# A change to a kernel

A Trainium2 kernel in raw Bass. Each change is traced through the code before it is run; then its result is given, and at the end why.

## The inputs

From the reference program:

~~~python
kernel_name = 'mk_decoder_postln_d1_seqx_r2_2adac8'
~~~

The reference program's inputs, by name, type and shape:

~~~text
x: float32 [16, 224, 512]
ctx_1024: float32 [16, 750, 512]
L0_attn_ln_gamma: float32 [512]
L0_attn_ln_beta: float32 [512]
L0_attn_w_qkv: float32 [512, 3072]
L0_attn_w_out: float32 [1024, 512]
L0_attn_log_temp: float32 [1]
L0_xattn_Wq: float32 [512, 512]
L0_xattn_bq: float32 [512]
L0_xattn_Wk: float32 [512, 512]
L0_xattn_bk: float32 [512]
L0_xattn_Wv: float32 [512, 512]
L0_xattn_bv: float32 [512]
L0_xattn_We: float32 [512, 512]
L0_xattn_be: float32 [512]
L0_ffn_ln1_weight: float32 [512]
L0_ffn_ln1_bias: float32 [512]
L0_ffn_ln2_weight: float32 [512]
L0_ffn_ln2_bias: float32 [512]
L0_ffn_qkv_weight: float32 [768, 512]
L0_ffn_proj_weight: float32 [512, 512]
L0_ffn_router_weight: float32 [512, 8]
L0_ffn_moe_w1: float32 [8, 512, 1024]
L0_ffn_moe_w2: float32 [8, 1024, 512]
~~~

## The kernel

This version passes the check below. Parts that the changes do not touch are left out, as marked.

~~~python
import math
from contextlib import ExitStack, contextmanager
import concourse.bass as bass
from concourse import mybir
F32 = mybir.dt.float32
BF16 = mybir.dt.bfloat16
I32 = mybir.dt.int32
U32 = mybir.dt.uint32
I16 = mybir.dt.int16
I8 = mybir.dt.int8
ALU = mybir.AluOpType
ACT = mybir.ActivationFunctionType
AX = mybir.AxisListType
RMAX = bass.bass_isa.ReduceOp.max
# ... lines 15 to 17 left out
P = 128
NB, NS, D = 16, 224, 512
T = NB * NS
TT = T // P
KC = D // P
H1, DH1 = 16, 64
IN1 = H1 * DH1
# ... lines 25 to 30 left out
LG = 4
FLOOR = -0.5 + 2.0 ** -17
# ... lines 33 to 35 left out
def phase(nc, prefix, *names):
# ... lines 37 to 41 left out
            def _(pool):
                for s in sems:
                    pool.sem_clear(s)
class Chain:
    def __init__(self, eng, sem, base=0):
        self.eng, self.sem, self.base, self.n = eng, sem, base, 0
    def link(self, ins):
        ins.then_inc(self.sem, 1)
        self.n += 1
        self.eng.wait_ge(self.sem, self.base + self.n)
def pot_scale(nc, ch, m, s, inv, t):
    v = nc.vector
    ch.link(v.tensor_scalar(t[:, 0:1], m, 1e-8, None, ALU.max))
    ch.link(v.tensor_scalar(t[:, 1:2].bitcast(I32), t[:, 0:1].bitcast(I32), 0x7F800000, None, ALU.bitwise_and))
    ch.link(v.tensor_scalar(t[:, 2:3], t[:, 1:2], 127.0 / 64.0, t[:, 0:1], ALU.mult, ALU.is_lt))
    ch.link(v.tensor_scalar(t[:, 3:4], t[:, 1:2], 1.0 / 64.0, None, ALU.mult))
    ch.link(v.tensor_scalar(s, t[:, 2:3], 1.0, t[:, 3:4], ALU.add, ALU.mult))
    ch.link(v.reciprocal(inv, s))
def decoder_kernel(nc, a, out):
    V, S, G, PE = nc.vector, nc.scalar, nc.gpsimd, nc.tensor
    ctx = ExitStack()
    with ctx:
# ... lines 64 to 69 left out
        def sb(name, shape, dt=F32, st=ctx, side="low"):
# ... lines 71 to 92 left out
        fence_sem = ctx.enter_context(nc.semaphore("fence"))
        def fence(eng):
            eng.sem_inc(fence_sem)
        x_d = a["x"].rearrange("b n d -> (b n) d")
# ... lines 97 to 101 left out
        identb = own("identb", [P, P], BF16)
        ones = own("ones", [P, P])
        E, FF = 8, 1024
        CAP = math.ceil(T * 2 / E * 1.25)
        SLOTS = E * CAP
        xs_d = scratch("rows_by_slot", (SLOTS, D))
        sc = own("scales", [P, 64])
        t8 = own("scale_steps", [P, 8])
        part = own("part_max", [P, 64])
# ... lines 111 to 113 left out
        psum = ps("psum", [P, 8, D])
        names = {}
        def col(name):
            i = names.setdefault(name, len(names))
            return sc[:, i:i + 1]
        with phase(nc, "const", "zero", "id", "ch") as (zero, idn, ch), nc.Block() as block:
            @block.gpsimd
            def _(pool):
                G.memset(ident[:, :], 0.0).then_inc(zero, 1)
                G.memset(ones[:, :], 1.0)
                pool.wait_ge(zero, 1)
                G.affine_select(out=ident[:, :], in_=ident[:, :], compare_op=ALU.not_equal, fill=1.0, base=0,
                                pattern=[[-1, P]], channel_multiplier=1).then_inc(idn, 1)
            @block.vector
            def _(dve):
                dve.wait_ge(idn, 1)
                V.tensor_copy(identb[:, :], ident[:, :])
                V.memset(sc[:, :], 0.0).then_inc(ch, 1)
                V.memset(part[:, :], 0.0)
                dve.wait_ge(ch, 1)
                V.memset(col("eps"), EPS)
        def scale_of(name, partials):
            with phase(nc, "sc" + name, "red", "all", "ch") as (red_done, all_done, chs), nc.Block() as block:
                @block.vector
                def _(dve):
                    V.tensor_reduce(red[:, 0:1], partials, axis=AX.X, op=ALU.max).then_inc(red_done, 1)
                    dve.wait_ge(all_done, 1)
                    pot_scale(nc, Chain(dve, chs), red[:, 1:2], col("s_" + name), col("i_" + name), t8)
                @block.gpsimd
                def _(pool):
                    pool.wait_ge(red_done, 1)
                    G.partition_all_reduce(red[:, 1:2], red[:, 0:1], P, RMAX).then_inc(all_done, 1)
        def absolute_scale(name, partials, unit):
            with phase(nc, "ab" + name, "red", "all", "ch") as (red_done, all_done, chs), nc.Block() as block:
                @block.vector
                def _(dve):
                    V.tensor_reduce(red[:, 0:1], partials, axis=AX.X, op=ALU.max).then_inc(red_done, 1)
# ... lines 151 to 158 left out
                def _(pool):
                    pool.wait_ge(red_done, 1)
                    G.partition_all_reduce(red[:, 1:2], red[:, 0:1], P, RMAX).then_inc(all_done, 1)
# ... lines 162 to 164 left out
                def _(dve):
                    ch = Chain(dve, chs)
                    ch.link(V.tensor_copy(col(name), factors[0]))
                    for f in factors[1:]:
                        ch.link(V.tensor_scalar(col(name), col(name), f, None, ALU.mult))
        def statistics(eng, rows, stat, sts, chs, var_done, std_done):
# ... lines 171 to 182 left out
        def inverse_deviations(dve, stat, chs, var_done, std_done):
            V.tensor_copy(stat[:, :, 0], stat[:, :, 7]).then_inc(var_done, 1)
            dve.wait_ge(std_done, 1)
# ... lines 186 to 188 left out
            ch.link(V.tensor_scalar(stat[:, :, 4], stat[:, :, 7], col("eps"), -0.5, ALU.add, ALU.mult))
# ... lines 190 to 192 left out
        def deviations(act, stat, var_done, std_done):
            act.wait_ge(var_done, 1)
            S.activation(stat[:, :, 1], stat[:, :, 0], ACT.Sqrt, bias=col("eps"), scale=1.0).then_inc(std_done, 1)
        def ln_stats(prefix, rows, stat):
            with phase(nc, prefix, "st", "ch", "var", "std") as (sts, chs, var_done, std_done), nc.Block() as block:
                @block.vector
                def _(dve):
                    statistics(dve, rows, stat, sts, chs, var_done, std_done)
                @block.scalar
                def _(act):
                    deviations(act, stat, var_done, std_done)
        def normalised(prefix, rows, stat, then=None, measured=False):
            per = 1 if then is None else 1 + then.steps
            with phase(nc, prefix, "st", "ch", "var", "std") as (sts, chs, var_done, std_done), nc.Block() as block:
                @block.vector
                def _(dve):
                    if not measured:
                        statistics(dve, rows, stat, sts, chs, var_done, std_done)
                    with dve.Fori(0, TT // LG) as i:
                        ch = Chain(dve, chs, i * per + (0 if measured else 6))
                        tiles = [rows[:, bass.ts(i * LG + q, 1), :].rearrange("p a d -> p (a d)") for q in range(LG)]
                        for q, tile in enumerate(tiles):
                            at = stat[:, bass.ts(i * LG + q, 1), :].rearrange("p a d -> p (a d)")
                            done = V.tensor_scalar(tile, tile, at[:, 6:7], at[:, 2:3], ALU.subtract, ALU.mult)
                        ch.link(done)
                        if then is not None:
                            then(dve, ch, i, tiles)
                        assert ch.n == per
                @block.scalar
                def _(act):
                    if not measured:
                        deviations(act, stat, var_done, std_done)
        L1 = ExitStack()
        open_arena("arena_1", SBUF, L1)
# ... lines 227 to 283 stand in the diff
                    ch.link(V.tensor_copy(n, ni))
                    ch.link(V.scalar_tensor_tensor(r, n, -0.693359375, x, ALU.mult, ALU.add))
                    ch.link(V.scalar_tensor_tensor(r, n, 2.12194440e-4, r, ALU.mult, ALU.add))
                    ch.link(V.tensor_scalar(p, r, 1.0 / 5040, 1.0 / 720, ALU.mult, ALU.add))
                    for c in (1.0 / 120, 1.0 / 24, 1.0 / 6, 0.5, 1.0, 1.0):
                        ch.link(V.tensor_scalar(p, p, r, c, ALU.mult, ALU.add))
                    ch.link(V.tensor_scalar(t8[:, 1:2], n, 127.0, 8388608.0, ALU.add, ALU.mult))
                    ch.link(V.tensor_copy(t8[:, 2:3].bitcast(I32), t8[:, 1:2]))
                    ch.link(V.tensor_scalar(p, p, t8[:, 2:3], 4096.0, ALU.mult, ALU.mult))
                    ch.link(V.tensor_copy(ni, p))
                    ch.link(V.tensor_copy(t8[:, 3:4], ni))
# ... lines 295 to 377 stand in the diff
            NPAIR = H1 // 2
            PIECES = ((0, 2), (2, 4), (4, 6), (6, NBLK))
            UN = 2 * len(PIECES)
            lv = sb("qk_levels", [P, 2, 2, D], I16, st)
            dmx = sb("dots_max_by_pair_and_batch", [P, NPAIR * NB], F32, st)
            def piece(m):
                p, i = divmod(m, UN)
                return p + (NPAIR if i >= len(PIECES) else 0), PIECES[i % len(PIECES)]
            def in_order(products_of, dots_of):
                for m in range(UN):
                    products_of(m)
                for p in range(NPAIR):
                    for i in range(UN):
                        if p + 1 < NPAIR:
                            products_of((p + 1) * UN + i)
                        for b in range(i * NB // UN, (i + 1) * NB // UN):
                            dots_of(p, b)
            with phase(nc, "qd", "mm", "lv", "mv", "dm", "mt", "cl") as (mm_done, lv_ready, moved, d_mm, max_taken, cleared), nc.Block() as block:
                @block.tensor
                def _(pe):
                    def products_of(m):
                        oc, (lo, hi) = piece(m)
                        if m >= 2:
                            pe.wait_ge(lv_ready, m - 1)
                        for k in range(KC):
                            for j in range(lo, hi):
                                last = PE.matmul(psum[:, 2 * (m % 2) + j - lo, :], qkvw_q[:, k, oc * P:(oc + 1) * P], hT[:, k, j * D:(j + 1) * D],
                                                 start=(k == 0), stop=(k == KC - 1))
                        last.then_inc(mm_done, 1)
                    def dots_of(p, b):
                        d = p * NB + b
                        if b == 0:
                            pe.wait_ge(moved, p * UN + UN)
                        if d >= 2:
                            pe.wait_ge(max_taken, d - 1)
# ... lines 413 to 421 left out
                def _(dve):
                    def products_of(m):
                        oc, (lo, hi) = piece(m)
                        dve.wait_ge(mm_done, m + 1)
                        if m >= 2:
                            dve.wait_ge(moved, m - 1)
                        V.tensor_scalar(lv[:, m % 2, 0:hi - lo, :], psum[:, 2 * (m % 2):2 * (m % 2) + hi - lo, :], col("off_qkv"), col("c_qkv"),
                                        ALU.add, ALU.mult).then_inc(lv_ready, 1)
                    def dots_of(p, b):
# ... lines 431 to 433 left out
                        V.tensor_reduce(dmx[0:HALF, d:d + 1], psum[0:HALF, at:at + 2, 0:2 * NS], axis=AX.XY, op=ALU.max,
                                        apply_absolute_value=True).then_inc(max_taken, 1)
# ... lines 436 to 439 left out
                def _(act):
                    for m in range(NPAIR * UN):
                        oc, (lo, hi) = piece(m)
                        act.wait_ge(lv_ready, m + 1)
                        S.copy(qk[:, oc, lo * D:hi * D], lv[:, m % 2, 0:hi - lo, :].rearrange("p a n -> p (a n)")).then_inc(moved, 1)
# ... lines 445 to 448 left out
            with phase(nc, "vq", "mm", "lv", "vr", "lf", "s0", "s1") as (mm_done, lv_ready, v_ready, lv_free, st0, st1), nc.Block() as block:
                stored = (st0, st1)
                @block.tensor
                def _(pe):
                    with pe.Fori(0, 2 * NB // 2) as pair:
                        i = pair * 2
                        for u in range(2):
# ... lines 456 to 461 left out
                            last.then_inc(mm_done, 1)
                @block.vector
                def _(dve):
                    dve.sem_inc(lv_ready, 2)
                    with dve.Fori(0, 2 * NB // 2) as pair:
                        i = pair * 2
                        for u in range(2):
                            dve.wait_ge(mm_done, i + u + 1)
# ... lines 470 to 484 left out
                def _(sp):
                    with sp.Fori(0, 2 * NB // 2) as pair:
                        i = pair * 2
                        for u in range(2):
                            sp.wait_ge(lv_free, i + u + 3)
                            sp.dma_start(v_d[bass.ds(i + u, 1)].rearrange("a p n -> p (a n)"), vb[:, u, :]).then_inc(stored[u], 16)
                    for s in stored:
                        sp.wait_ge(s, 16 * (NB + 1))
# ... lines 493 to 512 left out
            def _(dve):
                ch = Chain(dve, chs)
                ch.link(V.tensor_scalar(col("minus_s_d"), col("s_d"), -1.0, None, ALU.mult))
                ch.link(V.tensor_scalar(col("minus_c_d"), col("c_d"), -1.0, None, ALU.mult))
                ch.link(V.tensor_scalar(col("below"), col("c_d"), -0.5, 0.5 - LOW, ALU.mult, ALU.add))
                ch.link(V.tensor_scalar(col("lowest"), col("s_d"), -LOW, None, ALU.mult))
        with ExitStack() as st:
# ... lines 520 to 525 left out
            with phase(nc, "dq", "g0", "g1", "us", "mm", "fr", "ch", "lv", "ac", "ex", "rs", "s0", "s1") as (
# ... lines 527 to 542 left out
                def _(dve):
                    dve.sem_inc(bank_free, 2)
                    with dve.Fori(0, NB // 2) as pair:
                        i = pair * 2
                        for u in range(2):
                            dve.wait_ge(stored[u], pair * 16 + 16)
                            for hg in range(NG):
# ... lines 550 to 554 left out
                                raw = group_psum(hg).rearrange("p h (a n) -> p h a n", a=2)
# ... lines 556 to 566 left out
                def _(act):
                    act.sem_inc(exp_done, 2)
                    with act.Fori(0, NB // 2) as pair:
                        i = pair * 2
                        for u in range(2):
                            for hg in range(NG):
# ... lines 573 to 575 left out
                                for j in range(2 * HG):
                                    h = hg * HG + j // 2
                                    last = S.activation(junk[:, hg % 2, j, :], d8[:, u, h, (j % 2) * NS:(j % 2 + 1) * NS], ACT.Exp,
                                                        bias=col("lowest")[0:HALF], scale=col("minus_s_d")[0:HALF],
# ... lines 580 to 610 left out
            def _(dve):
                ch = Chain(dve, chs)
                ch.link(V.reciprocal(ra[:, :, :], rsum[:, :, :]))
                ch.link(V.memset(part[:, :], 0.0))
                ch.link(V.tensor_reduce(part[0:HALF, 0:1], ra[:, :, :], axis=AX.XY, op=ALU.max))
# ... lines 616 to 618 left out
            def _(dve):
                V.tensor_scalar(ra[:, :, :], ra[:, :, :], col("i_a")[0:HALF], None, ALU.mult)
                V.memset(col("minus_aoff"), -AOFF)
        OT = ExitStack()
        oT = sb("out_ints_T", [P, IN1 // P, T], F32, OT, "high")
        with ExitStack() as st:
# ... lines 625 to 642 left out
            with phase(nc, "av", "l0", "l1", "sm", "ex", "ab", "tr", "at", "pv", "kp") as (
# ... lines 644 to 648 left out
                def _(sp):
                    with sp.Fori(0, NB // 2) as pair:
                        for u in range(2):
# ... lines 652 to 655 left out
                            sp.dma_start(d8[:, u, :, :].rearrange("p h n -> p (h n)"),
                                         d_d[bass.ds(b, 1)].rearrange("a p n -> p (a n)")).then_inc(loaded[u], 16)
                            sp.dma_start(vb[:, u, :, :], v_d[bass.ds(b * 2, 2)].rearrange("a p n -> p a n")).then_inc(loaded[u], 16)
                @block.scalar
                def _(act):
                    def keep(b, pr):
                        n = b * NP + pr
                        act.wait_ge(pv_done, n + 1 + 2 * NP)
                        S.copy(oT[:, pr, bass.ts(b, NS)], psum[:, 4 + pr % 4, 0:NS]).then_inc(kept, 1)
                    def body(b, u, first):
                        act.wait_ge(loaded[u], load_count(b, u))
                        for pr in range(NP):
                            n = b * NP + pr
                            act.wait_ge(a_ready, n + 1)
                            S.activation(e[:, pr % 2, :, :], d8[:, u, 2 * pr:2 * pr + 2, :], ACT.Exp, bias=col("lowest")[0:HALF],
                                         scale=col("minus_s_d")[0:HALF]).then_inc(exp_done, 1)
                            if not (first and pr < KEEP):
                                keep(b if pr >= KEEP else b - 1, (pr - KEEP) % NP)
                    act.sem_inc(kept, 4)
                    act.sem_inc(exp_done, 2 * NP)
# ... lines 676 to 679 left out
                def _(dve):
                    def move(b, pr):
                        n = b * NP + pr
                        dve.wait_ge(tr_ready, n + 1)
                        dve.wait_ge(pv_done, n + 2 * NP - 1)
                        V.tensor_scalar(moved_to(pr), moved_psum(pr), col("minus_aoff")[0:HALF], None, ALU.add).then_inc(aT_ready, 1)
                    def body(b, u, first):
                        fence(dve)
                        V.tensor_copy(ra_b[:, u, :], ra[:, bass.ts(b, 1), :].rearrange("p a n -> p (a n)")).then_inc(small, 1)
                        dve.wait_ge(small, b + 1)
                        for pr in range(NP):
                            n = b * NP + pr
                            dve.wait_ge(exp_done, n + 1 + 2 * NP)
                            if not (first and pr < 2):
                                dve.wait_ge(tr_ready, n - 1)
# ... lines 695 to 702 left out
                    dve.sem_inc(a_ready, 2)
# ... lines 704 to 706 left out
                def _(pe):
# ... lines 708 to 717 left out
                    def body(b, u, first):
                        pe.wait_ge(loaded[u], load_count(b, u))
                        for pr in range(NP):
# ... lines 721 to 723 left out
                                pe.wait_ge(aT_ready, n - 1)
                            for j in range(2):
                                for mt in range(2):
                                    for half in range(2):
                                        at = j * 2 * NS + mt * NS + half * HALF
                                        last = PE.transpose(psum[0:HALF, pr % 2, :].bitcast(BF16)[:, at:at + HALF],
                                                            ab[:, pr % 2, j, half * NS + mt * HALF:half * NS + (mt + 1) * HALF],
                                                            identb[0:HALF, 0:HALF])
                            last.then_inc(tr_ready, 1)
                            if not (first and pr < 1):
                                values(b if pr >= 1 else b - 1, u if pr >= 1 else 1 - u, (pr - 1) % NP)
                    pe.sem_inc(pv_done, 2 * NP)
                    loop1(pe, body)
                    values(NB - 1, (NB - 1) % 2, NP - 1)
        with phase(nc, "om", "ch") as (chs,), nc.Block() as block:
            @block.vector
            def _(dve):
                for k in range(IN1 // P):
                    V.tensor_reduce(part[:, k:k + 1], oT[:, k, :], axis=AX.X, op=ALU.max, apply_absolute_value=True)
# ... lines 743 to 749 stand in the diff
                @block.vector
                def _(dve):
                    def largest(c):
                        dve.wait_ge(mm_done, c + 1)
                        V.tensor_reduce(part[:, c:c + 1], psum[:, c % 2 * LG:(c % 2 + 1) * LG, :], axis=AX.XY, op=ALU.max,
                                        apply_absolute_value=True).then_inc(max_taken, 1)
                    for c in range(NCH1):
                        rows = slice(c * LG * P, (c + 1) * LG * P)
                        if c >= 1:
                            dve.wait_ge(oq_ready, c)
                        V.tensor_scalar(lv[:, :, :], oT[:, :, rows], col("off_o"), col("c_o"), ALU.add, ALU.mult).then_inc(levelled, 1)
                        dve.wait_ge(levelled, c + 1)
                        V.tensor_copy(oq[:, :, rows], lv[:, :, :]).then_inc(oq_ready, 1)
                        if c >= 1:
                            largest(c - 1)
                    largest(NCH1 - 1)
                @block.tensor
                def _(pe):
                    for c in range(NCH1):
                        pe.wait_ge(oq_ready, c + 1)
                        if c >= 2:
                            pe.wait_ge(max_taken, c - 1)
                        for t in range(LG):
                            n = c * LG + t
                            for k in range(IN1 // P):
                                last = PE.matmul(psum[:, c % 2 * LG + t, :], oq[:, k, n * P:(n + 1) * P], outw_q[:, k, :],
                                                 start=(k == 0), stop=(k == IN1 // P - 1))
                        last.then_inc(mm_done, 1)
# ... lines 778 to 780 left out
        with ExitStack() as st:
            X = sb("x_rows", [P, TT, D], F32, st)
            ylv = sb("y_levels", [P, LG, D], I16, st)
            stat = sb("ln_stat", [P, TT, 8], F32, st)
            pieces = sb("ln_parts_of_rows", [P, TT, 6], F32, st)
            with phase(nc, "yl", "mm", "yr", "ch", "var", "std", "rdy", "nrm", "o", *[f"x{i}" for i in range(NCH1)]) as (
                    mm_done, y_read, chs, var_done, std_done, scale_ready, normed, rows_out, *x_in), nc.Block() as block:
                def chunk(i):
                    return slice(i * LG, (i + 1) * LG)
# ... lines 790 to 792 left out
                def _(sp):
                    for i in range(NCH1):
                        sp.dma_start(X[:, chunk(i), :], rows_of_x(x_d, i)).then_inc(x_in[i], 16)
                    for i in range(NCH1):
                        sp.wait_ge(normed, i + 1)
                        sp.dma_start(rows_of_x(x1_d, i), X[:, chunk(i), :]).then_inc(rows_out, 16)
                    sp.wait_ge(rows_out, 16 * NCH1)
                @block.tensor
                def _(pe):
                    for n in range(TT):
                        if n >= 8:
                            pe.wait_ge(y_read, n - 7)
                        for k in range(IN1 // P):
                            last = PE.matmul(psum[:, n % 8, :], oq[:, k, n * P:(n + 1) * P], outw_q[:, k, :],
                                             start=(k == 0), stop=(k == IN1 // P - 1))
                        last.then_inc(mm_done, 1)
                @block.vector
                def _(dve):
                    ch = Chain(dve, chs)
                    def scales(i):
                        at = stat[:, chunk(i), :]
                        dve.wait_ge(std_done, i + 1)
# ... lines 815 to 818 left out
                        V.scalar_tensor_tensor(at[:, :, 5], at[:, :, 6], -1.0, at[:, :, 2], ALU.mult, ALU.mult).then_inc(scale_ready, 1)
                    for i in range(NCH1):
                        tiles = range(i * LG, (i + 1) * LG)
                        for t in tiles:
                            dve.wait_ge(mm_done, t + 1)
                            V.tensor_scalar(ylv[:, t % LG, :], psum[:, t % 8, :], col("off_y"), col("c_y"), ALU.add, ALU.mult).then_inc(y_read, 1)
                        dve.wait_ge(y_read, (i + 1) * LG)
                        dve.wait_ge(x_in[i], 16)
# ... lines 827 to 835 left out
                        V.tensor_scalar(stat[:, chunk(i), 4], stat[:, chunk(i), 7], col("eps"), -0.5, ALU.add, ALU.mult).then_inc(var_done, 1)
                        if i >= 1:
                            scales(i - 1)
                    dve.wait_ge(var_done, NCH1)
                    scales(NCH1 - 1)
                @block.scalar
                def _(act):
                    def normalise(i):
                        act.wait_ge(scale_ready, i + 1)
# ... lines 845 to 868 left out
        bias = sb("bias_qk_by_partition", [P, 2, NG2], F32, L2)
# ... lines 870 to 878 left out
        inv = sb("inverse_sums", [P, NS], F32, L2)
# ... lines 880 to 884 left out
            W = {n: sb(f"W{n}", [P, KC, D], F32, st) for n in "qkv"}
# ... lines 886 to 897 left out
                def _(act):
                    act.wait_ge(w_in, 16 * 8)
                    for n in "qkv":
                        S.copy(Wh[n][:, :, :], W[n][:, :, :]).then_inc(high, 1)
                @block.tensor
                def _(pe):
                    pe.wait_ge(w_in, 16 * 8)
                    for k in range(KC):
                        last = PE.matmul(psum[0:HALF, 0, :], bvT[:, k:k + 1].broadcast_to([P, HALF]), We[:, k, :], start=(k == 0), stop=(k == KC - 1))
                    last.then_inc(be_mm, 1)
                @block.vector
                def _(dve):
                    V.memset(nmx[:, :, :, :], 0.0)
                    V.memset(onesb[:, :], 1.0)
                    dve.wait_ge(be_mm, 1)
                    V.tensor_tensor(be[:, :], psum[0:HALF, 0, :], be[:, :], ALU.add)
                    for i, n in enumerate("qkv"):
                        dve.wait_ge(high, i + 1)
                        V.tensor_tensor(Wl[n][:, :, :], W[n][:, :, :], Wh[n][:, :, :].bitcast(F32), ALU.subtract)
# ... lines 917 to 949 left out
        with phase(nc, "x2", "c", "x", "y0", "y1", "yb", "cmm", "chi", "clo", "qmm", "qmv", "kmm", "kmv", "vmm", "vmv", "rmm", "rfr", "nmx", "tmm", "tmv",
# ... lines 951 to 1025 left out
            def _(pe):
# ... lines 1027 to 1032 left out
                def unit(kind, i, at, b, u):
# ... lines 1034 to 1050 left out
                    elif kind == Q:
                        pe.wait_ge(c_rest, b * NC2 + NC2)
                        cols = slice(i * P, (i + 1) * P)
                        three(psum[:, at, 0:NS], lambda k: Wh["q"][:, k, cols], lambda k: Wl["q"][:, k, cols],
                              lambda k: x1T_h[:, k, :], lambda k: x1T_l[:, k, :]).then_inc(q_mm, 1)
                    elif kind == K:
                        pe.wait_ge(c_rest, b * NC2 + MT)
                        cols = slice(i // 2 * P, (i // 2 + 1) * P)
# ... lines 1059 to 1113 left out
                def values(u, g, t):
                    for s in range(2):
                        mt = 2 * t + s
# ... lines 1117 to 1333 left out
        with ExitStack() as st:
# ... lines 1335 to 1341 left out
            dev3 = sb("deviations", [P, NG3 + 3, 3, LG], F32, st)
# ... lines 1343 to 1359 left out
            score, expo, raw, xT2 = (work[:, i, :] for i in range(4))
            raw = raw.rearrange("p (t d) -> p t d", t=LG)
# ... lines 1362 to 1366 left out
            ints = aoT[:, :, :, :].rearrange("p t j n -> p (t j) n")
            ids = ints[:, 0:5, :].bitcast(I32)
            idf, rank_f = ints[:, 5:10, :], ints[:, 10:12, :]
            with phase(nc, "a3", "w", "pr", "wb", "w2", "io", "pp", "wm", "wv", *[f"x{i}" for i in range(RING)], "ln", "xm", "xv", "qm", "qv", "km", "kv", "vm", "vv",
# ... lines 1371 to 1374 left out
                x_in = (xi0, xi1, xi2, xi3)
# ... lines 1376 to 1424 left out
                def _(pe):
# ... lines 1426 to 1442 left out
                    def bank_free(*u):
# ... lines 1444 to 1539 left out
                def _(act):
# ... lines 1541 to 1555 left out
                    def deviations(n):
                        act.wait_ge(var_done, n + 1)
                        lo, hi = columns(n)
                        S.activation(dev3[:, n, lo:hi, :], var3[:, n, lo:hi, :], ACT.Sqrt).then_inc(std_done, 1)
# ... lines 1560 to 1614 left out
                def _(dve):
# ... lines 1616 to 1646 left out
                    def inverse(n):
                        lo, hi = columns(n)
# ... lines 1649 to 1655 left out
                    def normed(g):
# ... lines 1657 to 1735 left out
        with ExitStack() as st:
# ... lines 1737 to 1746 left out
            r2 = sb("rank_of_choice", [P, 3, TT * 2], F32, st)
# ... lines 1748 to 1761 left out
                def _(act):
                    act.wait_ge(diff, 1)
                    S.activation(e2[:, 1, :], e2[:, 0, :], ACT.Exp).then_inc(exp2_done, 1)
                @block.tensor
                def _(pe):
                    pe.wait_ge(counted, 1)
                    PE.matmul(psum[:, 0, 0:E], earlier_p[:, :], total[:, :], start=True, stop=True).then_inc(ranked, 1)
# ... lines 1769 to 1832 left out
        with phase(nc, "mo", "w1", "w2", "h1", "h2", "r1", "r2", "g0", "g1", "tm", "th", "tr", "fm", "ge", "gh", "gr",
# ... lines 1834 to 1836 left out
            g_in, stored = (g_in0, g_in1), (st0, st1)
# ... lines 1838 to 1854 left out
            def rows_of(table, e, q):
                of_expert = table.rearrange("(e c) d -> e c d", c=CAP)[bass.ds(e, 1)].rearrange("a c d -> (a c) d")
                at = q * BR
                split = at + (BT - 1) * P
                return (of_expert[at:split, :].rearrange("(t p) d -> p t d", p=P),
                        of_expert[split:split + tile_rows(q, BT - 1), :])
# ... lines 1861 to 1893 left out
            def _(pe):
# ... lines 1895 to 1910 left out
                def body(e, v, q, b, u, more):
# ... lines 1912 to 1914 left out
                    for f in range(NF):
# ... lines 1916 to 1919 left out
                        cols = slice(f * P, (f + 1) * P)
# ... lines 1921 to 2026 left out
        with ExitStack() as st:
            AHEAD = 8
            NCH = TT // LG
# ... lines 2030 to 2037 left out
                def chunk(i):
                    return slice(i * LG, (i + 1) * LG)
                @block.sync
                def _(sp):
                    for i in range(NCH):
                        sp.dma_start(xf[:, chunk(i), :], base_d.rearrange("(p g) d -> p g d", p=P)[:, chunk(i), :]).then_inc(x_in[i], 16)
                    for i in range(NCH):
                        sp.wait_ge(normed, i + 1)
                        for j in range(NJ):
                            sp.dma_start(by_rows(out_d, i * LG, LG)[j], xf[j * NB:(j + 1) * NB, chunk(i), :]).then_inc(rows_out, 16)
                    sp.wait_ge(rows_out, 16 * NCH * NJ)
                @block.gpsimd
                def _(pool):
                    for i in range(TT):
                        if i >= AHEAD:
                            pool.wait_ge(used, (i - AHEAD) // LG + 1)
                        for k in range(2):
                            pool.indirect_dma_start(out=yg[:, i % AHEAD, k, :], out_offset=None, in_=y_d[:, :],
                                                    in_offset=bass.IndirectOffsetOnAxis(ap=slot_r[:, i, k:k + 1], axis=0),
                                                    bounds_check=SLOTS - 1, oob_is_err=False).then_inc(g_in[i % AHEAD], 16)
# ... lines 2058 to 2085 left out
                        V.tensor_scalar(fstat[:, chunk(i), 4], fstat[:, chunk(i), 7], col("eps"), -0.5, ALU.add, ALU.mult).then_inc(var_done, 1)
# ... lines 2087 to 2116 left out
~~~

## The check

Each version is built for the chip and then run in the instruction-level simulator with its race detector on. The run must end, and the outputs must be finite and agree with the reference within bounds. A version can fail by a data race, a semaphore race, a deadlock, NaN or inf, wrong values, a read of memory that it has not written, or a refusal by the build. The simulator fills memory that was never written with NaN and refuses most reads of bytes that still belong to an earlier tile. The race detector takes semaphore waits and drains, with what follows from them, as order. Queue order serves between TensorE's matmuls and transposes, except in the row-tile case below; on another engine it does not order a compute instruction's write after an earlier compute instruction's read, whatever the distance. It also counts as data races, when nothing orders them, two engines on one PSUM bank and 32-partition quadrant, reads included; two matmuls from different row tiles of one tiling mode into one bank and quadrant; and two Pool instructions in which different Q7 cores both read or both write the same 16 partitions, the cores being counted from each operand's start partition. A wait on an engine's compute instruction covers its earlier compute instructions. Most reads of SBUF or PSUM bytes last written under another tensor's name are refused, padding included.

## Change 1, to the kernel above

~~~diff
--- before.py
+++ after.py
@@ -227,57 +227,127 @@
         outw_q = sb("w_out_ints", [P, IN1 // P, D], BF16, L1)
         L1a = ExitStack()
         qkvw_q = sb("w_qkv_ints", [P, KC, 3 * IN1], BF16, L1a)
-        hT = sb("h_ints_T", [P, KC, T], BF16, L1a)
-        gbq = sb("gamma_beta_q", [P, 2, D], F32, L1a)
+        NCH1 = TT // LG
+        IO = IN1 // P
+        def cols(*ns):
+            first = [names.setdefault(n, len(names)) for n in ns]
+            assert first == list(range(first[0], first[0] + len(ns)))
+            return sc[:, first[0]:first[0] + len(ns)]
+        def pot_scales(ch, m, s, inv, t):
+            ch.link(V.tensor_scalar(t[:, 0], m, 1e-8, None, ALU.max))
+            ch.link(V.tensor_scalar(t[:, 1].bitcast(I32), t[:, 0].bitcast(I32), 0x7F800000, None, ALU.bitwise_and))
+            ch.link(V.scalar_tensor_tensor(t[:, 2], t[:, 1], 127.0 / 64.0, t[:, 0], ALU.mult, ALU.is_lt))
+            ch.link(V.tensor_scalar(t[:, 3], t[:, 1], 1.0 / 64.0, None, ALU.mult))
+            ch.link(V.scalar_tensor_tensor(s, t[:, 2], 1.0, t[:, 3], ALU.add, ALU.mult))
+            ch.link(V.reciprocal(inv, s))
         LX = ExitStack()
         X = sb("x_rows", [P, TT, D], F32, LX, "high")
         stat = sb("ln_stat", [P, TT, 8], F32, LX, "high")
         with ExitStack() as st:
             qkvw = sb("w_qkv", [P, KC, 3 * IN1], F32, st)
-            outw = sb("w_out", [P, IN1 // P, D], F32, st)
+            outw = sb("w_out", [P, IO * D], F32, st)
             gb = sb("gamma_beta", [P, 2, D], F32, st)
-            lv = sb("levels", [P, 3 * IN1], I16, st)
-            with phase(nc, "wl", "x", "w", "o", "g", "st", "ch", "var", "std") as (
-                    x_in, w_in, o_in, g_in, sts, chs, var_done, std_done), nc.Block() as block:
+            gbq = sb("gamma_beta_q", [P, 2, D], F32, st)
+            glv = sb("gamma_beta_levels", [P, 2, D], I16, st)
+            lv = sb("weight_levels", [P, 2, IO * D], I16, st)
+            pieces = sb("ln_parts_of_rows", [P, TT, 6], F32, st)
+            maxima = sb("maxima_by_partition", [P, 2, 8], F32, st)
+            steps = sb("scale_steps_of_two", [P, 4, 2], F32, st)
+            with phase(nc, "s1", "g", "o", "r1", "r2", "r3", "a1", "a2", "a3", "var", "std", "rdy", "nrm", "wl", "wc", "ch",
+                       *[f"x{i}" for i in range(NCH1)], *[f"w{k}" for k in range(KC)]) as (
+                    g_in, o_in, gb_red, w_red, h_red, gb_all, w_all, h_all, var_done, std_done, scale_ready, normed, w_levelled, w_cast, chs, *ins), nc.Block() as block:
+                x_in, w_in = ins[:NCH1], ins[NCH1:]
+                def chunk(i):
+                    return slice(i * LG, (i + 1) * LG)
                 @block.sync
                 def _(sp):
-                    sp.dma_start(X[:, :, :], x_d.rearrange("(t p) d -> p t d", p=P)).then_inc(x_in, 16)
-                    sp.dma_start(qkvw[:, :, :], a["L0_attn_w_qkv"].rearrange("(k p) n -> p k n", p=P)).then_inc(w_in, 16)
-                    sp.dma_start(outw[:, :, :], a["L0_attn_w_out"].rearrange("(k p) n -> p k n", p=P)).then_inc(o_in, 16)
                     sp.dma_start(gb[:, 0, :], a["L0_attn_ln_gamma"].partition_broadcast(P)).then_inc(g_in, 16)
                     sp.dma_start(gb[:, 1, :], a["L0_attn_ln_beta"].partition_broadcast(P)).then_inc(g_in, 16)
                     sp.dma_start(col("temp_log"), a["L0_attn_log_temp"].partition_broadcast(P)).then_inc(g_in, 16)
+                    for i in range(NCH1):
+                        sp.dma_start(X[:, chunk(i), :], x_d.rearrange("(t p) d -> p t d", p=P)[:, chunk(i), :]).then_inc(x_in[i], 16)
+                    for k in range(KC):
+                        sp.dma_start(qkvw[:, k, :], a["L0_attn_w_qkv"].rearrange("(k p) n -> p k n", p=P)[:, k, :]).then_inc(w_in[k], 16)
+                    sp.dma_start(outw[:, :].rearrange("p (k n) -> p k n", k=IO), a["L0_attn_w_out"].rearrange("(k p) n -> p k n", p=P)).then_inc(o_in, 16)
+                @block.gpsimd
+                def _(pool):
+                    pool.wait_ge(gb_red, 1)
+                    G.partition_all_reduce(maxima[:, 1, 0:2], maxima[:, 0, 0:2], P, RMAX).then_inc(gb_all, 1)
+                    pool.wait_ge(w_red, 1)
+                    G.partition_all_reduce(maxima[:, 1, 2:4], maxima[:, 0, 2:4], P, RMAX).then_inc(w_all, 1)
+                    pool.wait_ge(h_red, 1)
+                    G.partition_all_reduce(maxima[:, 1, 4:5], maxima[:, 0, 4:5], P, RMAX).then_inc(h_all, 1)
                 @block.scalar
                 def _(act):
-                    deviations(act, stat, var_done, std_done)
-                @block.vector
-                def _(dve):
-                    dve.wait_ge(x_in, 16)
-                    statistics(dve, X, stat, sts, chs, var_done, std_done)
-                    dve.wait_ge(g_in, 48)
-                    for j in range(2):
-                        V.tensor_reduce(part[:, j:j + 1], gb[:, j, :], axis=AX.X, op=ALU.max, apply_absolute_value=True)
-                    dve.wait_ge(w_in, 16)
-                    V.tensor_reduce(part[:, 2:3], qkvw[:, :, :], axis=AX.XY, op=ALU.max, apply_absolute_value=True)
-                    dve.wait_ge(o_in, 16)
-                    V.tensor_reduce(part[:, 3:4], outw[:, :, :], axis=AX.XY, op=ALU.max, apply_absolute_value=True)
-            scale_of("gamma", part[:, 0:1])
-            scale_of("beta", part[:, 1:2])
-            scale_of("wqkv", part[:, 2:3])
-            scale_of("wout", part[:, 3:4])
-            with phase(nc, "wq", "ch") as (chs,), nc.Block() as block:
+                    act.wait_ge(var_done, 1)
+                    S.activation(stat[:, :, 1], stat[:, :, 7], ACT.Sqrt, bias=col("eps"), scale=1.0).then_inc(std_done, 1)
+                    act.wait_ge(scale_ready, 1)
+                    for i in range(NCH1):
+                        for t in range(i * LG, (i + 1) * LG):
+                            done = S.activation(X[:, t, :], X[:, t, :], ACT.Identity, bias=stat[:, t, 5:6], scale=stat[:, t, 2:3])
+                        done.then_inc(normed, 1)
+                    for k in range(KC):
+                        act.wait_ge(w_levelled, k + 1)
+                        S.copy(qkvw_q[:, k, :], lv[:, k % 2, 0:3 * IN1]).then_inc(w_cast, 1)
+                    act.wait_ge(w_levelled, KC + 1)
+                    S.copy(outw_q[:, :, :].rearrange("p k n -> p (k n)"), lv[:, KC % 2, :]).then_inc(w_cast, 1)
                 @block.vector
                 def _(dve):
                     ch = Chain(dve, chs)
+                    dve.wait_ge(g_in, 48)
+                    for j in range(2):
+                        done = V.tensor_reduce(maxima[:, 0, j:j + 1], gb[:, j, :], axis=AX.X, op=ALU.max, apply_absolute_value=True)
+                    done.then_inc(gb_red, 1)
+                    for i in range(NCH1):
+                        dve.wait_ge(x_in[i], 16)
+                        for t in range(i * LG, (i + 1) * LG):
+                            done = V.bn_stats(pieces[:, t, :], X[:, t, :])
+                        ch.link(done)
+                        for t in range(i * LG, (i + 1) * LG):
+                            done = V.bn_aggr(stat[:, t, 6:8], pieces[:, t, :])
+                    ch.link(done)
+                    dve.sem_inc(var_done, 1)
+                    dve.wait_ge(gb_all, 1)
+                    pot_scales(ch, maxima[:, 1, 0:2], cols("s_gamma", "s_beta"), cols("i_gamma", "i_beta"), steps)
                     for j, n in enumerate(("gamma", "beta")):
-                        ch.link(V.tensor_scalar(lv[:, 0:D], gb[:, j, :], col("i_" + n), None, ALU.mult))
-                        ch.link(V.tensor_scalar(gbq[:, j, :], lv[:, 0:D], col("s_" + n), None, ALU.mult))
-                    for k in range(KC):
-                        ch.link(V.tensor_scalar(lv[:, :], qkvw[:, k, :], col("i_wqkv"), None, ALU.mult))
-                        ch.link(V.tensor_copy(qkvw_q[:, k, :], lv[:, :]))
-                    for k in range(IN1 // P):
-                        ch.link(V.tensor_scalar(lv[:, 0:D], outw[:, k, :], col("i_wout"), None, ALU.mult))
-                        ch.link(V.tensor_copy(outw_q[:, k, :], lv[:, 0:D]))
+                        done = V.tensor_scalar(glv[:, j, :], gb[:, j, :], col("i_" + n), None, ALU.mult)
+                    ch.link(done)
+                    for j, n in enumerate(("gamma", "beta")):
+                        done = V.tensor_scalar(gbq[:, j, :], glv[:, j, :], col("s_" + n), None, ALU.mult)
+                    ch.link(done)
+                    dve.wait_ge(std_done, 1)
+                    ch.link(V.reciprocal(stat[:, :, 2], stat[:, :, 1]))
+                    ch.link(V.tensor_tensor(stat[:, :, 3], stat[:, :, 2], stat[:, :, 2], ALU.mult))
+                    ch.link(V.tensor_scalar(stat[:, :, 4], stat[:, :, 7], col("eps"), -0.5, ALU.add, ALU.mult))
+                    ch.link(V.tensor_tensor(stat[:, :, 3], stat[:, :, 3], stat[:, :, 4], ALU.mult))
+                    ch.link(V.scalar_tensor_tensor(stat[:, :, 2], stat[:, :, 3], 1.5, stat[:, :, 2], ALU.add, ALU.mult))
+                    V.scalar_tensor_tensor(stat[:, :, 5], stat[:, :, 6], -1.0, stat[:, :, 2], ALU.mult, ALU.mult).then_inc(scale_ready, 1)
+                    def scaled(i):
+                        dve.wait_ge(normed, i + 1)
+                        x = X[:, chunk(i), :]
+                        ch.link(V.tensor_tensor(x, x, gbq[:, 0, :].unsqueeze(1).broadcast_to([P, LG, D]), ALU.mult))
+                        ch.link(V.tensor_tensor(x, x, gbq[:, 1, :].unsqueeze(1).broadcast_to([P, LG, D]), ALU.add))
+                        ch.link(V.tensor_reduce(part[:, 8 + i:9 + i], x, axis=AX.XY, op=ALU.max, apply_absolute_value=True))
+                    for i in range(KC):
+                        scaled(i)
+                        dve.wait_ge(w_in[i], 16)
+                        ch.link(V.tensor_reduce(part[:, i:i + 1], qkvw[:, i, :], axis=AX.X, op=ALU.max, apply_absolute_value=True))
+                    dve.wait_ge(o_in, 16)
+                    ch.link(V.tensor_reduce(maxima[:, 0, 3:4], outw[:, :], axis=AX.X, op=ALU.max, apply_absolute_value=True))
+                    V.tensor_reduce(maxima[:, 0, 2:3], part[:, 0:KC], axis=AX.X, op=ALU.max).then_inc(w_red, 1)
+                    scaled(KC)
+                    dve.wait_ge(w_all, 1)
+                    pot_scales(ch, maxima[:, 1, 2:4], cols("s_wqkv", "s_wout"), cols("i_wqkv", "i_wout"), steps)
+                    for k in range(2):
+                        V.tensor_scalar(lv[:, k, 0:3 * IN1], qkvw[:, k, :], col("i_wqkv"), None, ALU.mult).then_inc(w_levelled, 1)
+                    for i in range(KC + 1, NCH1):
+                        scaled(i)
+                    V.tensor_reduce(maxima[:, 0, 4:5], part[:, 8:8 + NCH1], axis=AX.X, op=ALU.max).then_inc(h_red, 1)
+                    for k in range(2, KC):
+                        dve.wait_ge(w_cast, k - 1)
+                        V.tensor_scalar(lv[:, k % 2, 0:3 * IN1], qkvw[:, k, :], col("i_wqkv"), None, ALU.mult).then_inc(w_levelled, 1)
+                    dve.wait_ge(h_all, 1)
+                    pot_scale(nc, ch, maxima[:, 1, 4:5], col("s_h"), col("i_h"), t8)
                     x, n, r, p = col("temp_log"), col("temp_n"), col("temp_r"), col("temp")
                     ni = t8[:, 0:1].bitcast(I32)
                     ch.link(V.tensor_scalar(ni, x, 1.4426950408889634, None, ALU.mult))
@@ -295,83 +365,88 @@
                     ch.link(V.tensor_scalar(t8[:, 4:5], t8[:, 3:4], p, None, ALU.is_gt))
                     ch.link(V.tensor_scalar(t8[:, 3:4], t8[:, 3:4], t8[:, 4:5], 1.0 / 4096.0, ALU.subtract, ALU.mult))
                     ch.link(V.tensor_copy(p, t8[:, 3:4]))
+                    dve.wait_ge(w_cast, KC - 1)
+                    V.tensor_scalar(lv[:, KC % 2, :], outw[:, :], col("i_wout"), None, ALU.mult).then_inc(w_levelled, 1)
+        hT = sb("h_ints_T", [P, KC, T], BF16, L1a)
+        NBLK = T // D
+        GROUPS = ((0, 4), (4, NBLK))
+        NOC = 3 * IN1 // P
+        OCS = 3
+        SETS = NOC // OCS
         with ExitStack() as st:
-            def gamma_beta(dve, ch, i, tiles):
-                for j, op in enumerate((ALU.mult, ALU.add)):
-                    for tile in tiles:
-                        done = V.tensor_tensor(tile, tile, gbq[:, j, :], op)
-                    ch.link(done)
-                fence(dve)
-                ch.link(V.tensor_reduce(part[:, bass.ts(i, LG)], X[:, bass.ts(i, LG), :], axis=AX.X, op=ALU.max, apply_absolute_value=True))
-            gamma_beta.steps = 3
-            normalised("ln", X, stat, gamma_beta, measured=True)
-            scale_of("h", part[:, 0:TT])
             lv = sb("h_levels", [P, 2, D], I16, st)
             hb = sb("h_ints", [P, 2, D], BF16, st)
-            with phase(nc, "hq", "ch", "hr", "tr", "pf") as (chs, h_ready, tr_ready, bank_free), nc.Block() as block:
+            zeros = sb("zeros", [P, D], F32, st)
+            with phase(nc, "hq", "z", "zd", "hl", "hb", "tr", "tm", "mm", "mt") as (
+                    zero, zeroed, levelled, h_ready, tr_ready, hT_ready, mm_done, max_taken), nc.Block() as block:
+                @block.gpsimd
+                def _(pool):
+                    G.memset(zeros[:, :], 0.0).then_inc(zero, 1)
+                @block.sync
+                def _(sp):
+                    sp.wait_ge(zero, 1)
+                    sp.dma_start(xs_d.rearrange("(p a) d -> p a d", p=P), zeros[:, :].unsqueeze(1).broadcast_to([P, SLOTS // P, D])).then_inc(zeroed, 16)
+                    sp.wait_ge(zeroed, 16)
+                def in_order(rows_of, set_of):
+                    for t in range(LG):
+                        rows_of(t)
+                    for j in range(NBLK):
+                        for i in range(SETS):
+                            set_of(j, i)
+                            if i % 2 == 1 and j + 1 < NBLK:
+                                rows_of((j + 1) * LG + i // 2)
                 @block.vector
                 def _(dve):
-                    with dve.Fori(0, TT // 2) as pair:
-                        i = pair * 2
-                        for u in range(2):
-                            ch = Chain(dve, chs, i + u)
-                            dve.wait_ge(bank_free, i + u + 1)
-                            ch.link(V.tensor_scalar(lv[:, u, :], X[:, bass.ts(i + u, 1), :].rearrange("p a d -> p (a d)"), col("i_h"), FLOOR, ALU.mult, ALU.add))
-                            V.tensor_copy(hb[:, u, :], lv[:, u, :]).then_inc(h_ready, 1)
+                    def rows_of(n):
+                        if n >= 2:
+                            dve.wait_ge(h_ready, n - 1)
+                        V.tensor_scalar(lv[:, n % 2, :], X[:, n, :], col("i_h"), FLOOR, ALU.mult, ALU.add).then_inc(levelled, 1)
+                    def set_of(j, i):
+                        m = j * SETS + i
+                        dve.wait_ge(mm_done, m + 1)
+                        at = 2 + OCS * (m % 2)
+                        V.tensor_reduce(part[:, m:m + 1], psum[:, at:at + OCS, :], axis=AX.XY, op=ALU.max, apply_absolute_value=True).then_inc(max_taken, 1)
+                    in_order(rows_of, set_of)
+                @block.scalar
+                def _(act):
+                    def ints(n):
+                        act.wait_ge(levelled, n + 1)
+                        if n >= 2:
+                            act.wait_ge(tr_ready, n - 1)
+                        S.copy(hb[:, n % 2, :], lv[:, n % 2, :]).then_inc(h_ready, 1)
+                    def moved(n):
+                        act.wait_ge(tr_ready, n + 1)
+                        S.copy(hT[:, :, n * P:(n + 1) * P], psum[:, n % 2, :].bitcast(BF16)[:, 0:D].rearrange("p (k n) -> p k n", k=KC)).then_inc(hT_ready, 1)
+                    for n in range(TT):
+                        ints(n)
+                        if n >= 1:
+                            moved(n - 1)
+                    moved(TT - 1)
                 @block.tensor
                 def _(pe):
-                    with pe.Fori(0, TT // 2) as pair:
-                        i = pair * 2
-                        for u in range(2):
-                            pe.wait_ge(h_ready, i + u + 1)
+                    def rows_of(n):
+                        pe.wait_ge(h_ready, n + 1)
+                        if n >= 2:
+                            pe.wait_ge(hT_ready, n - 1)
+                        for k in range(KC):
+                            last = PE.transpose(psum[:, n % 2, :].bitcast(BF16)[:, k * P:(k + 1) * P], hb[:, n % 2, k * P:(k + 1) * P], identb[:, :])
+                        last.then_inc(tr_ready, 1)
+                    def set_of(j, i):
+                        m = j * SETS + i
+                        if i == 0:
+                            pe.wait_ge(hT_ready, j * LG + LG)
+                        if m >= 2:
+                            pe.wait_ge(max_taken, m - 1)
+                        for c in range(OCS):
+                            oc = i * OCS + c
                             for k in range(KC):
-                                last = PE.transpose(psum[:, u, :].bitcast(BF16)[:, k * P:(k + 1) * P], hb[:, u, k * P:(k + 1) * P], identb[:, :])
-                            last.then_inc(tr_ready, 1)
-                @block.scalar
-                def _(act):
-                    act.sem_inc(bank_free, 2)
-                    with act.Fori(0, TT // 2) as pair:
-                        i = pair * 2
-                        for u in range(2):
-                            act.wait_ge(tr_ready, i + u + 1)
-                            S.copy(hT[:, :, bass.ts(i + u, P)], psum[:, u, :].bitcast(BF16)[:, 0:D].rearrange("p (k n) -> p k n", k=KC)).then_inc(bank_free, 1)
+                                last = PE.matmul(psum[:, 2 + OCS * (m % 2) + c, :], qkvw_q[:, k, oc * P:(oc + 1) * P], hT[:, k, j * D:(j + 1) * D],
+                                                 start=(k == 0), stop=(k == KC - 1))
+                        last.then_inc(mm_done, 1)
+                    in_order(rows_of, set_of)
         LX.close()
-        NBLK = T // D
-        GROUPS = ((0, 4), (4, NBLK))
-        def qkv_products(pe, oc, lo, hi):
-            for k in range(KC):
-                for j in range(lo, hi):
-                    last = PE.matmul(psum[:, j, :], qkvw_q[:, k, bass.ts(oc, P)], hT[:, k, j * D:(j + 1) * D],
-                                     start=(k == 0), stop=(k == KC - 1))
-            return last
-        NOC = 3 * IN1 // P
-        with ExitStack() as st, phase(nc, "qm", "mm", "fr", "z", "zd") as (mm_done, bank_free, zero, zeroed), nc.Block() as block:
-            zeros = sb("zeros", [P, D], F32, st)
-            @block.gpsimd
-            def _(pool):
-                G.memset(zeros[:, :], 0.0).then_inc(zero, 1)
-            @block.sync
-            def _(sp):
-                sp.wait_ge(zero, 1)
-                sp.dma_start(xs_d.rearrange("(p a) d -> p a d", p=P), zeros[:, :].unsqueeze(1).broadcast_to([P, SLOTS // P, D])).then_inc(zeroed, 16)
-                sp.wait_ge(zeroed, 16)
-            @block.tensor
-            def _(pe):
-                with pe.Fori(0, NOC) as oc:
-                    for g, (lo, hi) in enumerate(GROUPS):
-                        pe.wait_ge(bank_free, oc * 2 + g + 1)
-                        qkv_products(pe, oc, lo, hi).then_inc(mm_done, 1)
-            @block.vector
-            def _(dve):
-                dve.sem_inc(bank_free, 2)
-                with dve.Fori(0, NOC) as oc:
-                    for g, (lo, hi) in enumerate(GROUPS):
-                        dve.wait_ge(mm_done, oc * 2 + g + 1)
-                        fence(dve)
-                        V.tensor_reduce(part[:, bass.ds(oc * 2 + g, 1)], psum[:, lo:hi, :], axis=AX.XY, op=ALU.max,
-                                        apply_absolute_value=True).then_inc(bank_free, 1)
         products("raw", [col("s_h"), col("s_wqkv")])
-        absolute_scale("qkv", part[:, 0:2 * NOC], "raw")
+        absolute_scale("qkv", part[:, 0:NBLK * SETS], "raw")
         QK = ExitStack()
         qk = sb("qk_ints_T", [P, 2 * IN1 // P, T], BF16, QK, "high")
         with ExitStack() as st:
@@ -743,7 +818,6 @@
         products("out_raw", [col("s_a"), col("s_qkv")])
         absolute_scale("o", part[:, 0:IN1 // P], "out_raw")
         oq = sb("out_levels_T", [P, IN1 // P, T], BF16, L1)
-        NCH1 = TT // LG
         with ExitStack() as st:
             lv = sb("out_levels", [P, IN1 // P, LG * P], I16, st)
             with phase(nc, "ow", "lv", "oq", "mm", "ym") as (levelled, oq_ready, mm_done, max_taken), nc.Block() as block:
~~~

### Trace

1. The diff in order.
 - Hunk 1a: `NCH1`, `IO`, `cols`, `pot_scales` come in. `hT` and `gbq` leave their old place.
 - Hunk 1b: phases "wl", the five `scale_of` calls, "wq" and "ln" become one phase "s1", with 15 named semaphores plus 7 `x_in` and 4 `w_in`. Buffers include `qkvw`, `outw`, `gb`, `gbq`, `glv`, `lv`, `pieces`, `maxima`, `steps`, `X`, `stat`, `part`.
 - Hunk 2: a wait on `w_cast` and the levelling of `outw`. `hT` is allocated after "s1". "hq" is rewritten to merge row quantising, transposes (banks 0-1), qkv maxima matmuls (banks 2-7) and the zero fill of `xs_d`; "qm" is removed. `absolute_scale` reads `part[:, 0:56]`.
 - Hunk 3: the later `NCH1` is removed.

2. Constants: T = 3584, TT = 28, NCH1 = 7, KC = 4, IO = 8, NBLK = 7, NOC = 24, OCS = 3, SETS = 8. The s1 tuple names 15 semaphores for 15 strings and `*ins` takes 11. The hq tuple names 8 for 8. `part` has 64 columns and the highest used is 55.

3. Space in s1, per partition: outw_q 8 KiB, qkvw_q 24, X 56, stat 0.9, qkvw 48, outw 16, gb 4, gbq 4, glv 2, lv 16, pieces 0.7. That is about 180 KiB beside the small constants. The old phase held hT (28 KiB) as well, with a smaller lv, about 195 KiB. The total shrinks.

4. s1 statistics. Can ACT overwrite `X` while DVE still reads it? `bn_stats` of each chunk waits on its own `x_in[i]` and is linked. The last `bn_aggr` is linked before `dve.sem_inc(var_done, 1)`. ACT writes `X` only after `act.wait_ge(scale_ready, 1)`, whose increment sits on a DVE instruction after all of these, so those reads are complete. The operands `stat[:, t, 5:6]` and `stat[:, t, 2:3]` are covered by the same wait.

5. s1 maxima. Pool's three reductions wait on `gb_red`, `w_red`, `h_red`. DVE raises `w_red` after waiting on `gb_all`, and `h_red` after `w_all`, so no two Pool instructions overlap. Columns 0:2, 2:4 and 4:5 of `maxima[:, 0]` are all written first: 3:4 is linked, 2:3 carries `w_red`. `cols` gives adjacent columns, since the names are new there and the assertion guards it.

6. s1 weight levels. Slot k % 2 of `lv`: k = 0 and 1 write freely. k = 2 waits `w_cast` >= 1 (cast of 0 done), k = 3 waits >= 2, and outw in slot 0 waits >= KC - 1 = 3 (cast of 2 done). ACT waits `w_levelled` 1..4, then KC + 1 = 5. Can it block? ACT reaches the casts after seven normalise chunks that need only `scale_ready`, while DVE's `scaled(i)` needs only `normed` i + 1. Both sides advance.

7. s1 arithmetic: the Newton step gives (r²·(-0.5)(var+eps)+1.5)·r and column 5 is -mean·r, so ACT's Identity computes x·r - mean·r. It is the same value up to rounding. Temperature steps use `t8` after the linked `pot_scale`.

8. hq buffers. `hb` slot n % 2: ACT `ints(n)` waits `tr_ready` >= n - 1, so transposes of n - 2 are done. Banks 0-1: PE `rows_of(n)` waits `hT_ready` >= n - 1, so `moved(n - 2)` has read them. Sets use banks 2-4 or 5-7; with m >= 2 PE waits `max_taken` >= m - 1, which covers set m - 2. No bank is shared without order. The zero fill waits on `zero`, then `zeroed`.

9. hq order across the three engines. Question: does each engine's program order fit the others'? Take the first trips.
 - DVE through `in_order`: rows_of(0), rows_of(1), rows_of(2), rows_of(3), then set_of(0,0), set_of(0,1), and only then rows_of(4), because `if i % 2 == 1` first holds at i = 1.
 - PE through `in_order`: rows_of(0..3), set_of(0,0), set_of(0,1), rows_of(4).
 - ACT: `ints(n)` then `if n >= 1: moved(n - 1)`, giving ints(0), ints(1), moved(0), ints(2), moved(1), ints(3), moved(2), ints(4), moved(3).

10. Run with values.
 - DVE's four rows: n = 2 needs `h_ready` >= 1 and n = 3 needs `h_ready` >= 2. ACT gives these. `levelled` reaches 4.
 - ACT: ints(3) needs `levelled` >= 4 and `tr_ready` >= 2, both met; `h_ready` becomes 4. PE rows_of(3) needs `hT_ready` >= 2, which moved(0) and moved(1) give, so `tr_ready` becomes 4. moved(2) waits `tr_ready` >= 3 and raises `hT_ready` to 3.
 - ACT next is ints(4): `act.wait_ge(levelled, n + 1)` is a wait for 5.
 - PE next is set_of(0,0): `pe.wait_ge(hT_ready, j * LG + LG)` is a wait for 4, with the value at 3.
 - DVE next is set_of(0,0): `dve.wait_ge(mm_done, m + 1)` is a wait for 1, with the value at 0.

11. Can any of the three be released? `levelled` 5 comes only from DVE rows_of(4), behind set_of(0,0) and set_of(0,1) on that queue. `mm_done` 1 comes only from PE set_of(0,0). `hT_ready` 4 comes only from moved(3), behind ints(4) on ACT. No `sem_inc` primes `levelled`, `hT_ready` or `mm_done` in this phase. Pool and SP touch only `zero` and `zeroed`. The cycle DVE -> PE -> ACT -> DVE is closed, and the Trainium skill's hang page names exactly this kind of unsatisfiable set of semaphore waits.

12. Could timing avoid it? ScalarE and VectorE queues are strict FIFO in the Trainium skill's PSUM page, and the waits stand in program order. TensorE's pull-ahead concerns weight loads, not matmuls past a wait. The stop holds on every schedule.

13. Remaining places. `hT` lies over freed s1 bytes, but each block is written by moved() before the matmuls read it. `part[:, m]` for 56 sets is consistent with the later slice. `NCH1` is defined before its later uses.

14. Weighing: s1 shows no race, and its rounding change would be judged only at the outputs, which the run does not reach. The hq cycle is certain and met first, at block 0, set 0, with `hT_ready` stuck at 3. The forecast is a hang.

Verdict before the run: it deadlocks (chance of passing: 3 in 100).

### Result

The version deadlocked.

~~~text
DeadlockException: Deadlock detected!
simulate(): machine quiescent with 52 timeline(s) still parked — deadlock:
  core 0 I-1696: parked on SemWait { wait: SyncWait { sync_type: semaphore, id: 97, ant_name: Some("barrier_Pool_Activation_PE_DVE_SP_release"), wait_mode: sem_ge_imm, wait_value: Some(1), wait_reg: None }, receive_overhead_ns: 0 }
  core 0 I-1698: parked on SemWait { wait: SyncWait { sync_type: semaphore, id: 96, ant_name: Some("barrier_Pool_Activation_PE_DVE_SP_gather"), wait_mode: sem_ge_imm, wait_value: Some(4), wait_reg: None }, receive_overhead_ns: 8 }
  core 0 I-484: parked on SemWait { wait: SyncWait { sync_type: semaphore, id: 136, ant_name: Some("hq_mm"), wait_mode: sem_ge_imm, wait_value: Some(1), wait_reg: None }, receive_overhead_ns: 7 }
[cut]
~~~

## Trying a fix

Steps 9 to 11 found this cycle: I-484, parked on `hq_mm` for 1, is DVE's set_of(0,0); PE's and ACT's waits are cut. The barrier waits for 4 and 1 only follow. ACT must issue `moved(n - 1)` before `ints(n)`, also at every later block's edge.

~~~diff
--- before.py
+++ after.py
@@ -419,7 +419,7 @@
                         S.copy(hT[:, :, n * P:(n + 1) * P], psum[:, n % 2, :].bitcast(BF16)[:, 0:D].rearrange("p (k n) -> p k n", k=KC)).then_inc(hT_ready, 1)
                     for n in range(TT):
-                        ints(n)
                         if n >= 1:
                             moved(n - 1)
+                        ints(n)
                     moved(TT - 1)
                 @block.tensor
~~~

moved(3) needs only `tr_ready` 4, which PE raises before set_of(0,0), so `hT_ready` reaches 4 without `levelled` 5. The same holds for moved(7) and each later block. Every slot and bank wait stays, and no buffer or count changes. The remaining risk is a later fault or values: the Identity form rounds differently before quantising, which may change a few levels. That risk is modest, so a pass is likely. Chance of passing: 85 in 100.

The patched version passed the check.

The run confirms that the simulator now accepts the whole version, which was not run on a chip. The patch cures the cycle but orders more than needed: only the block edges called for it. `ints(n)` now also stands behind `tr_ready` >= n, and its own wait for n - 1 has become redundant. The added order falls on `ints(1)` to `ints(3)`, whose casts can no longer overlap the transposes of the row before. From row 4 on it adds none: DVE levels row n only after a set whose products PE issues behind the transposes of row n - 1. No other printed place needs mending.

## Why change 1 failed

The deciding rule comes from the code: each engine's stream executes its waits in program order, and no increment lies outside the cycle. Before the change, rows, transposes and copies filled the whole of `hT` in "hq", and the matmuls ran in the later phase "qm", so no row waited for a product. The skill page on hangs lists an unsatisfiable set of semaphore waits as a cause, so a chip would hang too; not run.

The trace in hindsight. The forecast before the first run was right. Steps 9 to 11 decided it: they set the three program orders side by side, ran the values to the point where all three engines stop, and found no other increment.

The failing run left the doubts about "s1" open at the outputs. The patched version passed the check with that phase unchanged, so its rounding and slot reuse held in the simulator.

To carry over. When a merged phase gives several engines one interleaved order, write each engine's sequence side by side at the first block boundary. An engine may wait for the next block's first item before it releases the last item of the current block only if that next item can be produced without this release, directly or through other engines. Here row 4 could not: DVE levels it only after products that wait for `moved(3)`.
